# A change to a kernel

A Trainium2 kernel in Tile. Each change is traced through the code before it is run; then its result is given, and at the end why.

## The inputs

From the reference program:

~~~python
kernel_name = 'mk_conv_preact_d2_conv_nhwc768_6fa7ff'
def setup_inputs(seed: int = 0):
    np.random.seed(seed)
    _w = jnp.asarray
    def _rec_inputs():
        import jax
        import jax.numpy as jnp
        _gk = jax.random.key(seed)
        x = -0.0005963 + 1.001 * jax.random.normal(jax.random.fold_in(_gk, 1), (4, 32, 32, 768), jnp.float32)
        return x
    x = _rec_inputs()
    def _L0_conv_setup():
        import jax, jax.numpy as jnp
        import numpy as np
        NUM_HEADS = 12
        def _get_rel_pos(size: int, rel_pos: jnp.ndarray) -> jnp.ndarray:
            coords = jnp.arange(size)[:, None] - jnp.arange(size)[None, :] + (size - 1)
            return rel_pos[coords]
        key = jax.random.key(seed)
        ks = jax.random.split(key, 6)
        C = 768
        hd = C // NUM_HEADS
        H = W = 32
        x = jax.random.normal(ks[0], (4, H, W, C), dtype=jnp.float32)
        Wqkv = jax.random.normal(ks[1], (C, 3 * C), dtype=jnp.float32) * 0.02
        Wproj = jax.random.normal(ks[2], (C, C), dtype=jnp.float32) * 0.02
        bproj = jax.random.normal(ks[3], (C,), dtype=jnp.float32) * 0.02
        rel_pos_h = jax.random.normal(ks[4], (2 * H - 1, hd), dtype=jnp.float32) * 0.02
        rel_pos_w = jax.random.normal(ks[5], (2 * W - 1, hd), dtype=jnp.float32) * 0.02
        return {'x': x, 'Wqkv': Wqkv, 'Wproj': Wproj, 'bproj': bproj, 'rel_pos_h': rel_pos_h, 'rel_pos_w': rel_pos_w}
    _L0_conv_all = _L0_conv_setup()
    _L0_conv_in = {k: v for k, v in _L0_conv_all.items() if k in ('Wqkv', 'Wproj', 'bproj', 'rel_pos_h', 'rel_pos_w', )}
    del _L0_conv_all
    def _L1_conv_setup():
        import jax, jax.numpy as jnp
        import numpy as np
        NUM_HEADS = 12
        def _rel_index(size):
            return jnp.arange(size)[:, None] - jnp.arange(size)[None, :] + (size - 1)
        key = jax.random.key(seed)
        ks = jax.random.split(key, 7)
        B, H, W, C = (192, 14, 14, 768)
        d = C // NUM_HEADS
        L = 2 * 14 - 1
        return {'x': jax.random.normal(ks[0], (B, H, W, C), dtype=jnp.float32), 'qkv_w': jax.random.normal(ks[1], (3 * C, C), dtype=jnp.float32) * 0.02, 'qkv_b': jax.random.normal(ks[2], (3 * C,), dtype=jnp.float32) * 0.02, 'proj_w': jax.random.normal(ks[3], (C, C), dtype=jnp.float32) * 0.02, 'proj_b': jax.random.normal(ks[4], (C,), dtype=jnp.float32) * 0.02, 'rel_pos_h': jax.random.normal(ks[5], (L, d), dtype=jnp.float32) * 0.02, 'rel_pos_w': jax.random.normal(ks[6], (L, d), dtype=jnp.float32) * 0.02}
    _L1_conv_all = _L1_conv_setup()
    _L1_conv_in = {k: v for k, v in _L1_conv_all.items() if k in ('qkv_w', 'qkv_b', 'proj_w', 'proj_b', 'rel_pos_h', 'rel_pos_w', )}
    del _L1_conv_all
    return {
        "x": x,
        "L0_conv_Wqkv": _L0_conv_in["Wqkv"],
        "L0_conv_Wproj": _L0_conv_in["Wproj"],
        "L0_conv_bproj": _L0_conv_in["bproj"],
        "L0_conv_rel_pos_h": _L0_conv_in["rel_pos_h"],
        "L0_conv_rel_pos_w": _L0_conv_in["rel_pos_w"],
        "L1_conv_qkv_w": _L1_conv_in["qkv_w"],
        "L1_conv_qkv_b": _L1_conv_in["qkv_b"],
        "L1_conv_proj_w": _L1_conv_in["proj_w"],
        "L1_conv_proj_b": _L1_conv_in["proj_b"],
        "L1_conv_rel_pos_h": _L1_conv_in["rel_pos_h"],
        "L1_conv_rel_pos_w": _L1_conv_in["rel_pos_w"],
    }
~~~

## The kernel

This version passes the check below.

~~~python
from contextlib import ExitStack
import concourse.bass as bass
import concourse.tile as tile
from concourse import mybir
from concourse._compat import with_exitstack
FP = mybir.dt.float32
AF = mybir.ActivationFunctionType
ALU = mybir.AluOpType
ENGINES = {getattr(mybir.EngineType, e) for e in ("PE", "DVE", "Activation", "Pool", "SP")}
P = 128
B, HW, C = 4, 32, 768
S = HW * HW
NH, D = 12, 64
NC = C // P
NT = S // P
NG, GS = 32, C // 32
EPS = 1e-5
SCALE = D ** -0.5
HALF = 512
LAYERS = 2
NP = NH // 2
FULL = 2 * HW - 1
BIG = 3.0e38
NX, NY = 2 * NC, NC + NC // 2
TOP, LOW = slice(0, D), slice(D, P)
@with_exitstack
def attention_blocks(ctx: ExitStack, tc: tile.TileContext, a: dict, out: bass.AP):
    nc = tc.nc
    PSUM = bass.MemoryType.PSUM
    const = ctx.enter_context(tc.tile_pool(name="const", bufs=1))
    wpool = ctx.enter_context(tc.tile_pool(name="weights", bufs=1))
    wopool = ctx.enter_context(tc.tile_pool(name="wo", bufs=2))
    xpool = ctx.enter_context(tc.tile_pool(name="x", bufs=1))
    apool = ctx.enter_context(tc.tile_pool(name="attn", bufs=11))
    qkpool = ctx.enter_context(tc.tile_pool(name="qk", bufs=2))
    vpool = ctx.enter_context(tc.tile_pool(name="v", bufs=3))
    scpool = ctx.enter_context(tc.tile_pool(name="sc", bufs=6))
    tbpool = ctx.enter_context(tc.tile_pool(name="tb", bufs=3))
    ptpool = ctx.enter_context(tc.tile_pool(name="pt", bufs=2))
    relpool = ctx.enter_context(tc.tile_pool(name="rel", bufs=3))
    iopool = ctx.enter_context(tc.tile_pool(name="io", bufs=4))
    small = ctx.enter_context(tc.tile_pool(name="small", bufs=4))
    dram = ctx.enter_context(tc.tile_pool(name="scratch", bufs=1, space=bass.MemoryType.DRAM))
    dram2 = ctx.enter_context(tc.tile_pool(name="scratch2", bufs=2, space=bass.MemoryType.DRAM))
    ps_s = ctx.enter_context(tc.tile_pool(name="ps_s", bufs=2, space=PSUM))
    ps_m = ctx.enter_context(tc.tile_pool(name="ps_m", bufs=2, space=PSUM))
    mid = [dram.tile([C, S], FP, tag=f"mid{b}", name=f"mid{b}") for b in range(B)]
    srcs = [[a["x"][b] for b in range(B)], mid]
    dsts = [mid, [out[b] for b in range(B)]]
    images = [(l, b) for l in range(LAYERS) for b in range(B)]
    NI = len(images)
    NPAIR = NI * NP
    w_of, wo_of = {}, {}
    tiles = [xpool.tile([P, HALF], FP, tag=f"x{k}", name=f"x{k}") for k in range(NX + NY)]
    x_of, y_of = {0: tiles[:NX]}, {0: tiles[NX:]}
    def make_room(im):
        x, y = x_of[im - 1], y_of[im - 1]
        x_of[im] = spare(im - 1) + y[:3]
        y_of[im] = y[3:NC] + x[NC:]
    def spare(im):
        return y_of[im][NC:] + x_of[im][:NC]
    def load_x(im, c, i, to=None):
        l, b = images[im]
        to = x_of[im][i * NC + c] if to is None else to
        nc.sync.dma_start(
            out=to, in_=srcs[l][b][c * P : (c + 1) * P, i * HALF : (i + 1) * HALF]
        )
    def load_w(g, which):
        im, pair = divmod(g, NP)
        if which == 2:
            w = wpool.tile([P, NC, 2 * P], FP, tag="wv", name=f"wv_{g}")
            src = a[f"wv{images[im][0]}"][pair // 2]
        else:
            w = wpool.tile([P, NC, P], FP, tag=f"w{which}", name=f"w_{g}_{which}")
            src = a[f"wqk{images[im][0]}"][pair, which]
        w_of[g, which] = w
        nc.sync.dma_start(out=w, in_=src.rearrange("p (c o) -> p c o", c=NC))
    for c in range(NC):
        for i in range(2):
            load_x(0, c, i)
    for which in range(3):
        load_w(0, which)
    tabs = {}
    def load_table(l):
        tabs[l] = const.tile([P, 2, 2 * HW], FP, tag="tab", name=f"tab{l}")
        nc.gpsimd.memset(tabs[l], 0.0)
        for i, ax in enumerate("hw"):
            src = a[f"rel{ax}{l}"]
            nc.sync.dma_start(out=tabs[l][:, i, FULL - src.shape[1] : FULL], in_=src)
    def scale_table(l):
        tab = tabs[l]
        for i, ax in enumerate("hw"):
            n = a[f"rel{ax}{l}"].shape[1]
            if n < FULL:
                nc.gpsimd.tensor_copy(
                    tab[:, i, : FULL - n],
                    tab[:, i, FULL - n : FULL - n + 1].to_broadcast([P, FULL - n]),
                )
        nc.gpsimd.tensor_scalar(tab, tab, 1.0 / SCALE, None, ALU.mult)
        tabs[l] = tab.rearrange("p a r -> p (a r)")
    load_table(0)
    scale_table(0)
    bo = []
    for l in range(LAYERS):
        t = const.tile([P, NC], FP, tag=f"bo{l}", name=f"bo{l}")
        nc.sync.dma_start(out=t, in_=a[f"bo{l}"])
        bo.append(t)
    bqkv = const.tile([P, 3, NP], FP, tag="bqkv", name="bqkv")
    nc.sync.dma_start(out=bqkv, in_=a["bqkv1"].rearrange("p (k n) -> p k n", k=3))
    mv_of = {
        im: const.tile([P, NC, 2], FP, tag=f"mv{im}", name=f"mv_{im}") for im in range(NI)
    }
    half_stats = {}
    def stats(im, c, i, x):
        if i == 0:
            half_stats[im] = small.tile([P, 2, 6], FP, tag="st", name=f"st_{im}_{c}")
        st = half_stats[im]
        nc.vector.bn_stats(st[:, i, :], x)
        if i == 1:
            nc.vector.bn_aggr(mv_of[im][:, c, :], st.rearrange("p i s -> p (i s)"))
    def norm(im):
        per = dram2.tile([C, 2], FP, tag="per", name=f"per_{im}")
        back = dram2.tile([C, 2], FP, tag="back", name=f"back_{im}")
        g = small.tile([NG, 2, GS, 2], FP, tag="g", bufs=1, name=f"g_{im}")
        st = small.tile([NG, 2, 6], FP, tag="gst", bufs=1, name=f"gst_{im}")
        mv = small.tile([NG, 3, 2], FP, tag="gmv", bufs=1, name=f"gmv_{im}")
        nrm = small.tile([P, NC, 2], FP, tag="nrm", bufs=2, name=f"nrm_{im}")
        queue = nc.sync if im else nc.scalar
        def gather():
            queue.dma_start(out=per.rearrange("(c p) s -> p c s", p=P), in_=mv_of[im])
        def by_group():
            queue.dma_start(out=g[:, 0, :, :], in_=per.rearrange("(g k) s -> g k s", k=GS))
        def groups():
            for k in range(2):
                nc.vector.bn_stats(st[:, k, :], g[:, 0, :, k])
                nc.vector.bn_aggr(mv[:, k, :], st[:, k, :])
            nc.vector.tensor_scalar(mv[:, 2, 0:1], mv[:, 0, 1:2], mv[:, 1, 0:1], EPS, ALU.add, ALU.add)
            nc.scalar.activation(mv[:, 2, 1:2], mv[:, 2, 0:1], AF.Sqrt)
        def inverses():
            nc.vector.reciprocal(mv[:, 2, 0:1], mv[:, 2, 1:2])
            for k, x in enumerate((mv[:, 0, 0:1], mv[:, 2, 0:1])):
                nc.vector.tensor_copy(g[:, 1, :, k], x.to_broadcast([NG, GS]))
            queue.dma_start(out=back.rearrange("(g k) s -> g k s", k=GS), in_=g[:, 1, :, :])
        def spread():
            queue.dma_start(out=nrm, in_=back.rearrange("(c p) s -> p c s", p=P))
        def apply(c, i):
            x = x_of[im][i * NC + c]
            nc.vector.tensor_scalar(
                x, x, nrm[:, c, 0:1], nrm[:, c, 1:2], ALU.subtract, ALU.mult
            )
        return {1: gather, 2: by_group, 4: groups, 5: inverses, 7: spread}, apply
    qk_of, v_of, rel_of, t_of = {}, {}, {}, {}
    def plain(g):
        return g % NP == 0 or g == 1
    def add(to, t, x, bias=None):
        if bias is None:
            nc.vector.tensor_tensor(to, t, x, ALU.add)
        else:
            nc.vector.scalar_tensor_tensor(to, t, bias, x, ALU.add, ALU.add)
    def project_in(g, unit):
        im, pair = divmod(g, NP)
        xs, ys = x_of[im], y_of[im]
        if unit == 0:
            for which in range(2):
                tag = "qk"[which]
                qk_of[g, which] = qkpool.tile([P, S], FP, tag=tag, name=f"{tag}_{g}")
        if plain(g):
            which, i = divmod(unit, 2)
            w, x = w_of[g, which], xs[i * NC : (i + 1) * NC]
        else:
            w, x = (
                (w_of[g, 0], xs[:NC]), (w_of[g, 4], ys[NC:]),
                (w_of[g, 3], xs[NC:]), (w_of[g, 1], ys[:NC]),
            )[unit]
        t = ps_m.tile([P, 2, HALF], FP, tag="m", name=f"pj_{g}_{unit}")
        for c in range(len(x)):
            for a in range(2):
                rows = slice(a * D, (a + 1) * D)
                nc.tensor.matmul(
                    t[:, a, :], lhsT=w[rows, c, :], rhs=x[c][rows, :],
                    start=(c == 0), stop=(c == len(x) - 1),
                )
            if c < len(x) - 1:
                yield True
        q = [
            qk_of[g, 0][:, i * HALF : (i + 1) * HALF].rearrange("p (m a) -> p m a", a=4)
            for i in range(2)
        ]
        k = qk_of[g, 1].rearrange("p (a m) -> p a m", a=4)
        k = [k[:, :, i * P : (i + 1) * P] for i in range(2)]
        u = [t[:, a, :].rearrange("p (m a) -> p m a", a=4) for a in range(2)]
        t = [x.rearrange("p m a -> p a m") for x in u]
        bias = [None, None]
        if images[im][0]:
            bias = [bqkv[:, which, pair : pair + 1] for which in range(2)]
        if plain(g):
            to = k[i]
            if which == 0:
                to, t = q[i], u
            if images[im][0] == 0:
                nc.scalar.copy(to, t[0])
            else:
                nc.scalar.activation(to, t[0], AF.Identity, bias=bias[which])
            add(to, t[1], to)
        elif unit == 0:
            nc.scalar.copy(k[0], t[0])
            add(q[0], u[1], k[0].rearrange("p a m -> p m a"), bias[0])
        elif unit == 1:
            add(k[0], t[0], k[0])
            add(k[0], t[1], k[0])
        elif unit == 2:
            add(k[1], t[0], k[0])
            add(q[1], u[1], k[1].rearrange("p a m -> p m a"), bias[0])
        else:
            add(k[1], t[0], k[1], bias[1])
            add(k[0], t[0], k[0], bias[1])
            nc.vector.tensor_tensor(k[0], k[0], t[1], ALU.subtract)
        if unit in ((0, 1) if plain(g) else (0, 2)):
            (later if g else mid).append(lambda: positions(g, 1 if unit else 0))
        if g + 1 < NPAIR:
            if unit == (1 if plain(g) else 0):
                later.append(lambda: load_w(g + 1, 0))
            if unit == 3:
                early.append(lambda: load_w(g + 1, 1))
        yield True
    def sum_weights(g):
        w = w_of[g, 0], w_of[g, 1]
        w3 = w_of[g, 3] = wpool.tile([P, NC, P], FP, tag="w3", name=f"w_{g}_3")
        w4 = w_of[g, 4] = wpool.tile([P, NC // 2, P], FP, tag="w4", name=f"w_{g}_4")
        def first():
            nc.scalar.copy(w3[TOP], w[1][LOW])
        def second():
            nc.gpsimd.tensor_tensor(w3[TOP], w3[TOP], w[1][TOP], ALU.add)
            nc.gpsimd.tensor_tensor(w3[LOW], w3[TOP], w[0][TOP], ALU.subtract)
            nc.scalar.copy(w4[TOP], w3[LOW, :3])
            nc.scalar.copy(w4[LOW], w3[LOW, 3:])
            nc.gpsimd.tensor_tensor(w3[LOW], w[0][LOW], w3[LOW], ALU.subtract)
            nc.gpsimd.tensor_tensor(w[1][TOP], w[0][TOP], w[1][TOP], ALU.subtract)
        return first, second
    def sum_input(im, n):
        xs, ys = x_of[im], y_of[im]
        def of(c):
            return (xs[c], xs[NC + c], ys[c], ys[NC + c % 3]) if 0 <= c < NC else 4 * [None]
        a, b, y, z = of(n)
        if a is not None:
            nc.scalar.copy(y[LOW], b[TOP])
        a, b, y, z = of(n - 1)
        if a is not None:
            nc.gpsimd.tensor_tensor(y[TOP], b[LOW], y[LOW], ALU.subtract)
        a, b, y, z = of(n - 2)
        if a is not None:
            half = TOP if n - 2 < 3 else LOW
            nc.vector.tensor_tensor(z[half], y[TOP], a[TOP], ALU.add)
            if n - 2 < 3:
                nc.scalar.copy(y[LOW], z[TOP])
        a, b, y, z = of(n - 3)
        if a is not None:
            nc.vector.tensor_tensor(y[LOW], (y if n - 3 < 3 else z)[LOW], a[LOW], ALU.subtract)
        for c in range(3 * n - 18, 3 * n - 15) if n in (6, 7) else ():
            a, b, y, z = of(c)
            (nc.gpsimd if c in (0, 3, 4) else nc.vector).tensor_tensor(
                b[TOP], b[TOP], a[TOP], ALU.subtract
            )
    def project_values(g, i):
        im, pair = divmod(g, NP)
        xs, w = x_of[im], w_of[g, 2]
        if i == 0:
            for h in range(2):
                v_of[g + h] = vpool.tile([P, NT, P], FP, tag="v", name=f"v_{g + h}")
        t = ps_m.tile([P, 2, 2, 2 * P], FP, tag="m", name=f"pv_{g}_{i}")
        for k in range(2):
            at = 2 * (i % 2) + k
            for c in range(NC):
                for a in range(2):
                    rows = slice(a * D, (a + 1) * D)
                    nc.tensor.matmul(
                        t[:, a, k, :],
                        lhsT=xs[i // 2 * NC + c][rows, at * P : (at + 1) * P], rhs=w[rows, c, :],
                        start=(c == 0), stop=(c == NC - 1),
                    )
                if c % 2 and (k, c) != (1, NC - 1):
                    yield True
        for h in range(2):
            to = v_of[g + h][:, 2 * i : 2 * i + 2, :]
            cols = slice(h * P, (h + 1) * P)
            part = v_of[g + h][:, 2 * i + 4 : 2 * i + 6, :] if i < 2 and g else to
            if i < 2 or g == 0:
                nc.scalar.copy(part, t[:, 0, :, cols])
            else:
                nc.vector.tensor_tensor(to, t[:, 0, :, cols], to, ALU.add)
            nc.vector.tensor_tensor(to, t[:, 1, :, cols], part, ALU.add)
        if i == 3 and g + 2 < NPAIR:
            later.append(lambda: load_w(g + 2, 2))
        yield True
    def positions(g, i):
        l = images[g // NP][0]
        q = qk_of[g, 0]
        if i == 0:
            t_of[g] = dram2.tile([S, 2 * P], FP, tag="tdr", name=f"tdr_{g}")
        ps = ps_m.tile([P, 2, 4, P], FP, tag="m", name=f"tp_{g}_{i}")
        for j in range(4):
            for h in range(2):
                rows = slice(h * D, (h + 1) * D)
                at = 4 * i + j
                nc.tensor.matmul(
                    ps[:, h, j, :], lhsT=q[rows, at * P : (at + 1) * P], rhs=tabs[l][rows, :],
                    start=True, stop=True,
                )
        td = t_of[g]
        for k in range(2):
            if g + 1 < NPAIR:
                t = iopool.tile([P, 2, 2, P], FP, tag="res", name=f"t_{g}_{i}_{k}")
            else:
                t = spare(g // NP)[4 + 2 * i + k].rearrange("p (j h r) -> p j h r", j=2, h=2)
            nc.scalar.copy(t, ps[:, :, 2 * k : 2 * k + 2, :].rearrange("p h j r -> p j h r"))
            at = (2 * i + k) * 2 * P
            nc.scalar.dma_start(
                out=td[at : at + 2 * P, :].rearrange("(j p) r -> p j r", p=P),
                in_=t.rearrange("p j h r -> p j (h r)"),
            )
        if i == 1:
            later.append(lambda: diagonals(g))
    def diagonals(g):
        td = t_of[g]
        rel_of[g] = []
        for half in range(2):
            rel = relpool.tile([P, 2, 2, NT // 2, HW], FP, tag="rel", name=f"rel_{g}_{half}")
            rel_of[g].append(rel)
            for h in range(2):
                for ax in range(2):
                    for y in range(4):
                        step = P * 2 * P - (4 if ax == 0 else 0)
                        at = HW * y * 2 * P + h * P + HW - 1 + 2 * HW * ax - (y if ax == 0 else 0)
                        src = bass.AP(
                            td.tensor, td.offset + at + half * (NT // 2) * step,
                            [[2 * P - ax, HW], [step, NT // 2], [1, HW]],
                        )
                        (nc.scalar if h and not g else nc.sync).dma_start(
                            out=rel[32 * y : 32 * y + 32, h, ax, :, :], in_=src
                        )
    sc_of, st_of, tb_of, pt_of, attn_of = {}, {}, {}, {}, {}
    def biases(g, n):
        rel, m = rel_of[g][n // 4], n % 4
        for h in range(2):
            sc = scpool.tile([P, HW, HW], FP, tag="sc", name=f"sc_{g}_{n}_{h}")
            sc_of[g, n, h] = sc
            shape = [P, 4, 8, HW]
            nc.gpsimd.tensor_tensor(
                sc.rearrange("p (a k) (u l) -> p a l (k u)", a=4, l=8),
                rel[:, h, 0, m, :].unsqueeze(1).unsqueeze(2).to_broadcast(shape),
                rel[:, h, 1, m, :].rearrange("p (l a) -> p a l", a=4).unsqueeze(3).to_broadcast(shape),
                ALU.add,
            )
    def scores(g, n):
        q, k = qk_of[g, 0], qk_of[g, 1]
        ps = [ps_s.tile([P, S], FP, tag="s", name=f"s_{g}_{n}_{h}") for h in range(2)]
        for i in range(2):
            cols = slice(i * HALF, (i + 1) * HALF)
            for h in range(2):
                rows = slice(h * D, (h + 1) * D)
                nc.tensor.matmul(
                    ps[h][:, cols], lhsT=q[rows, n * P : (n + 1) * P], rhs=k[rows, cols],
                    start=True, stop=True,
                )
        scale = SCALE if g // NP < B else SCALE * SCALE
        st = small.tile([P, 3, 2], FP, tag="sm", name=f"sm_{g}_{n}")
        st_of[g, n] = st
        for h in range(2):
            sc = sc_of[g, n, h].rearrange("p k j -> p (k j)")
            nc.vector.tensor_tensor_reduce(
                out=sc, in0=ps[h], in1=sc, scale=-scale, scalar=BIG, op0=ALU.add, op1=ALU.min,
                accum_out=st[:, 0, h : h + 1],
            )
            nc.scalar.activation(
                sc, sc, AF.Exp, bias=st[:, 0, h : h + 1], scale=-1.0,
                accum_out=st[:, 1, h : h + 1],
            )
    def divide(g, n):
        st = st_of[g, n]
        nc.vector.reciprocal(st[:, 2, :], st[:, 1, :])
        for h in range(2):
            sc = sc_of[g, n, h].rearrange("p k j -> p (k j)")
            if h == 0:
                nc.gpsimd.tensor_scalar(sc, sc, st[:, 2, h : h + 1], 1.0, ALU.mult, ALU.mult)
            else:
                nc.scalar.activation(sc, sc, AF.Copy, scale=st[:, 2, h : h + 1])
    def turn(g, n):
        quarter, j = divmod(n, 2)
        for h in range(2):
            if j == 0:
                tb_of[h] = tbpool.tile([P, HW, 2, HW], FP, tag="tb", name=f"tb_{g}_{n}_{h}")
            tb = tb_of[h]
            nc.vector.transpose(tb[:, :, j, :], sc_of[g, n, h])
            if j == 1:
                td = dram2.tile([P, S * 2], FP, tag=f"td{h}", name=f"td_{g}_{n}_{h}")
                nc.sync.dma_start(out=td, in_=tb.rearrange("p k n i -> p (k n i)"))
                (behind if quarter % 2 else behind2).append(
                    lambda queue=None, h=h, td=td: read_back(g, quarter, h, td, queue)
                )
    def read_back(g, quarter, h, td, queue=None):
        pt = ptpool.tile([P, 4, NT, 2 * HW], FP, tag=f"pt{h}", name=f"pt_{g}_{quarter}_{h}")
        pt_of[g, quarter, h] = pt
        (queue or nc.sync).dma_start(
            out=pt.rearrange("p r k t -> p r (k t)"),
            in_=td.rearrange("(r j) (a t) -> (j a) r t", r=4, a=4),
        )
    def weigh(g, quarters):
        half, first = divmod(quarters[0], 2)
        if first == 0:
            attn_of[g, half] = apool.tile([P, HALF], FP, tag="attn", name=f"attn_{g}_{half}")
        n = len(quarters)
        av = ps_m.tile([P, S], FP, tag="m", name=f"av_{g}_{quarters[0]}")[:, : n * 2 * P]
        for at, quarter in enumerate(quarters):
            for k in range(NT):
                for h in range(2):
                    rows = slice(h * D, (h + 1) * D)
                    nc.tensor.matmul(
                        av[rows, at * 2 * P : (at + 1) * 2 * P], lhsT=v_of[g][:, k, rows],
                        rhs=pt_of[g, quarter, h][:, :, k, :], start=(k == 0), stop=(k == NT - 1),
                    )
        at = first * 2 * P
        to = attn_of[g, half][:, at : at + n * 2 * P].rearrange("p (q n r i) -> p q r n i", q=n, n=2, r=4)
        av = av.rearrange("p (q r n i) -> p q r n i", q=n, n=2, r=4)
        im, pair = divmod(g, NP)
        if images[im][0] == 0:
            nc.vector.tensor_copy(to, av)
        else:
            for q in range(n):
                nc.vector.tensor_scalar(to[:, q], av[:, q], bqkv[:, 2, pair : pair + 1], None, ALU.add)
    def cuts(im):
        return [0, NC // 2, NC] if im + 1 < NI else [0, NC // 2, NC - 1, NC]
    parts = [
        (im, p, o, i) for im in range(NI) for p in range(2 if im + 1 < NI else 1)
        for o in range(NC) for i in range(2)
    ]
    place = {part: at for at, part in enumerate(parts)}
    part_of, res_of = {}, {}
    fetched = [0, 0]
    def fetch(upto):
        while fetched[0] <= min(upto, len(parts) - 1):
            im, p, o, i = parts[fetched[0]]
            c0, c1 = cuts(im)[p : p + 2]
            if i == 0:
                w = wopool.tile([P, NC // 2, P], FP, tag="wo", name=f"wo_{im}_{p}_{o}")
                nc.sync.dma_start(
                    out=w[:, : c1 - c0, :],
                    in_=a[f"wo{images[im][0]}"][o][:, c0 * P : c1 * P].rearrange(
                        "p (c o) -> p c o", o=P
                    ),
                )
                for c in range(c0, c1):
                    wo_of[im, o, c] = w[:, c - c0, :]
            fetched[0] += 1
        while fetched[1] <= min(upto, len(parts) - 1):
            im, p, o, i = parts[fetched[1]]
            l, b = images[im]
            if (p, o, i) == (0, 0, 0) and im + 1 < NI:
                part_of[im] = dram2.tile([C, S], FP, tag="part", name=f"part_{im}")
            if im + 1 < NI or 2 * o + i < 4:
                res = iopool.tile([P, HALF], FP, tag="res", name=f"res_{im}_{p}_{o}_{i}")
            else:
                res = spare(im)[2 * o + i - 4]
            res_of[im, p, o, i] = res
            src = srcs[l][b] if p == 0 else part_of[im]
            nc.sync.dma_start(out=res, in_=src[o * P : (o + 1) * P, i * HALF : (i + 1) * HALF])
            fetched[1] += 1
    def fetch_last():
        l = images[NI - 1][0]
        src = a[f"wo{l}"].rearrange("o p (c k) -> c p o k", c=NC)
        for c in range(NC // 2, NC):
            w = wpool.tile([P, NC, P], FP, tag=("w0", "w1", "w3")[c - 3], name=f"w_last_{c}")
            nc.sync.dma_start(out=w, in_=src[c])
            for o in range(NC):
                wo_of[NI - 1, o, c] = w[:, o, :]
    def project_out(im, p, o, i):
        l, b = images[im]
        end = im + 1 == NI
        rows = slice(o * P, (o + 1) * P)
        cols = slice(i * HALF, (i + 1) * HALF)
        c0, c1 = cuts(im)[p : p + 2]
        t = ps_m.tile([P, S], FP, tag="m", name=f"o_{im}_{p}_{o}_{i}")[:, :HALF]
        for c in range(c0, c1):
            nc.tensor.matmul(
                t, lhsT=wo_of[im, o, c], rhs=attn_of[im * NP + c, i],
                start=(c == c0), stop=(c == c1 - 1),
            )
            if c < c1 - 1:
                yield True
        to = res_of[im, 0 if end else p, o, i]
        if p == 0:
            res = res_of[im, p, o, i]
            nc.vector.scalar_tensor_tensor(to, t, bo[l][:, o : o + 1], res, ALU.add, ALU.add)
        else:
            nc.vector.tensor_tensor(to, t, to, ALU.add)
        if p == 1 and l + 1 < LAYERS:
            stats(im + B, o, i, to)
        dst = (part_of[im] if p == 0 and not end else dsts[l][b])[rows, cols]
        if not end:
            early.append(lambda: nc.sync.dma_start(out=dst, in_=to))
        elif p == 2:
            nc.sync.dma_start(out=dst, in_=to)
        if i == 1 and (im, p, o, i) in place:
            if end and o > 1:
                fetch(place[im, p, o, i] + 4)
        yield True
    early, mid, later, behind, behind2 = [], [], [], [], []
    def run(todo):
        while todo:
            todo.pop(0)()
    def prepare(g):
        todo = [
            (project_in(g, unit), NC // 2 if unit == 1 and not plain(g) else NC)
            for unit in range(4) if g < NPAIR
        ]
        if g % 2:
            return todo + [(project_values(g - 1, i), NC) for i in (2, 3)]
        return todo + [(project_values(g, i), NC) for i in (0, 1) if g < NPAIR]
    def put_out(im, p, groups):
        c0, c1 = cuts(im)[p : p + 2]
        return [(project_out(im, p, at // 2, at % 2), c1 - c0) for at in groups]
    def take(groups, n):
        while groups and n > 0:
            group, count = groups[0]
            if next(group, None) is None:
                groups.pop(0)
            else:
                groups[0] = (group, count - 1)
                n -= 1
        while groups and groups[0][1] == 0:
            for _ in groups.pop(0)[0]:
                pass
    with tc.manual_schedule(engines=ENGINES):
        for c in range(NC):
            for i in range(2):
                stats(0, c, i, x_of[0][i * NC + c])
        stages, apply = norm(0)
        for n in sorted(stages):
            stages[n]()
        for i in range(2):
            for c in range(NC):
                apply(c, i)
        todo = prepare(0)
        take(todo, 2 * NC)
        mid.pop(0)()
        take(todo, NC)
        mid.pop(0)()
        later.pop()()
        take(todo, 2 * NC)
        run(early)
        run(later)
        biases(0, 0)
        scores(0, 0)
        divide(0, 0)
        biases(0, 1)
        units = [(g, n) for g in range(NPAIR) for n in range(NT)]
        for at, (g, n) in enumerate(units):
            im, pair = divmod(g, NP)
            end = im + 1 == NI
            if n == 0:
                shares = [6, 6, 0, 6, 12, 6, 0, 12] if g + 1 >= NPAIR or plain(g + 1) else [9, 6, 0, 6, 6, 6, 0, 12]
                ins = (todo if at == 0 else []) + prepare(g + 1)
                if pair < 3:
                    if at == 0:
                        shares = [12, 6, 0, 6, 12, 6, 0, 0]
                    todo = ins + (put_out(im - 1, 1, range(4 * pair, 4 * pair + 4)) if im else [])
                elif pair < NP - 1:
                    todo = ins + put_out(im, 0, range(4 * pair - 12, 4 * pair - 8))
                    if pair == 3 and not end:
                        stages, apply = norm(im + 1)
                else:
                    todo = ins + put_out(im, 0, range(8, 12))
                    if end:
                        fetch_last()
                        todo += put_out(im, 1, range(12)) + put_out(im, 2, range(0, 12, 2))
                        shares = [6, 6, 0, 6, 6, 2, 0, 4]
            if pair == 4 and not end:
                if n == 0:
                    make_room(im + 1)
                for c in range(3 * n - 3, 3 * n) if 1 <= n <= 4 else ():
                    load_x(im + 1, c % NC, c // NC)
            if (im, pair) == (B - 1, 4) and n in (5, 7):
                (load_table if n == 5 else scale_table)(1)
            run(early)
            early, later = later, early
            upto = 4 * (pair % 3) + 3
            if n == 5 and (im, pair) >= (0, 3):
                fetch(place[((im, 0) if pair >= 3 else (im - 1, 1)) + divmod(upto, 2)])
            ask = [divmod(g + 3, NP)] if n == 1 else []
            if im == 0 and pair < 3:
                ask = [(0, 2 * pair + n // 4)] if n in (1, 4) else []
            for im2, c in ask if im < B else ():
                for i in range(2):
                    if im2 + 1 < B:
                        x = iopool.tile([P, HALF], FP, tag="res", name=f"x_{im2 + 1}_{c}_{i}")
                        load_x(im2 + 1, c, i, x)
                        later.append(lambda im=im2 + 1, c=c, i=i, x=x: stats(im, c, i, x))
            if at + 2 < len(units):
                biases(*units[at + 2])
            if at + 1 < len(units):
                scores(*units[at + 1])
            run(behind)
            behind, behind2 = behind2, behind
            if pair == 3 and n in stages and not end:
                stages[n]()
            share = shares[n]
            first = 3 if n == NT - 1 else 2 if end and pair == NP - 1 and n in (3, 4) else 0
            first = min(first, share)
            take(todo, first)
            share -= first
            turn(g, n)
            if at + 1 < len(units):
                divide(*units[at + 1])
            if pair == 4 and not end:
                for c in {2: (0, 1), 4: (2, 3), 6: (4, 5, 6), 7: range(7, NX)}.get(n, ()):
                    apply(c % NC, c // NC)
            if g + 2 < NPAIR and not plain(g + 2) and n in (6, 7):
                if n == 6:
                    sums = sum_weights(g + 2)
                sums[n - 6]()
            if pair == NP - 1 and not end:
                sum_input(im + 1, n)
            elif g == 0 or pair == 0 and n == 0:
                sum_input(im, n if g == 0 else NT)
            elif g == 1 and n == 0:
                sum_input(0, NT)
            take(todo, share)
            if n == 6:
                weigh(g, (0, 1))
            elif n == 2 and g:
                weigh(g - 1, (2, 3))
        for read in behind:
            read(nc.scalar)
        take(todo, 12)
        for quarter in (2, 3):
            weigh(NPAIR - 1, (quarter,))
        todo = put_out(NI - 1, 2, range(1, 12, 2))
        take(todo, len(todo))
def kernel(
    x, L0_conv_Wqkv, L0_conv_Wproj, L0_conv_bproj, L0_conv_rel_pos_h, L0_conv_rel_pos_w,
    L1_conv_qkv_w, L1_conv_qkv_b, L1_conv_proj_w, L1_conv_proj_b, L1_conv_rel_pos_h,
    L1_conv_rel_pos_w,
):
    import concourse.bacc as bacc
    import numpy as np
    from concourse.bass_utils import run_bass_kernel_spmd
    def by_pair(w):
        w = w.reshape(NC, P, 3, NP, P)[:, :, :2]
        return w.transpose(3, 2, 1, 0, 4).reshape(NP, 2, P, NC * P)
    def by_two(w):
        w = w[:, 2 * C :].reshape(NC, P, NP // 2, 2 * P)
        return w.transpose(2, 1, 0, 3).reshape(NP // 2, P, NC * 2 * P)
    def by_output(w):
        return w.reshape(NC, P, NC, P).transpose(2, 1, 0, 3).reshape(NC, P, NC * P)
    def table(r):
        r = np.asarray(r)[::-1].T
        return np.concatenate([r, r], axis=0)
    arrays = {
        "x": np.asarray(x).reshape(B, S, C).transpose(0, 2, 1),
        "wqk0": by_pair(np.asarray(L0_conv_Wqkv)),
        "wqk1": by_pair(np.asarray(L1_conv_qkv_w).T),
        "wv0": by_two(np.asarray(L0_conv_Wqkv)),
        "wv1": by_two(np.asarray(L1_conv_qkv_w).T),
        "wo0": by_output(np.asarray(L0_conv_Wproj)),
        "wo1": by_output(np.asarray(L1_conv_proj_w).T),
        "bqkv1": np.asarray(L1_conv_qkv_b).reshape(3 * NP, P).T,
        "bo0": np.asarray(L0_conv_bproj).reshape(NC, P).T,
        "bo1": np.asarray(L1_conv_proj_b).reshape(NC, P).T,
        "relh0": table(L0_conv_rel_pos_h),
        "relw0": table(L0_conv_rel_pos_w),
        "relh1": table(L1_conv_rel_pos_h),
        "relw1": table(L1_conv_rel_pos_w),
    }
    arrays = {n: np.ascontiguousarray(v) for n, v in arrays.items()}
    nc = bacc.Bacc("TRN2", target_bir_lowering=False, num_devices=1)
    aps = {n: nc.dram_tensor(f"in_{n}", v.shape, FP, kind="ExternalInput").ap() for n, v in arrays.items()}
    out = nc.dram_tensor("out", (B, C, S), FP, kind="ExternalOutput").ap()
    with tile.TileContext(nc) as tc:
        attention_blocks(tc, aps, out)
    r = run_bass_kernel_spmd(nc, [{f"in_{n}": v for n, v in arrays.items()}], core_ids=[0])
    got = r.results[0]["out"]
    return np.ascontiguousarray(got.transpose(0, 2, 1)).reshape(B, HW, HW, C)
~~~

## The check

Each version is built for the chip and then run in the instruction-level simulator with its race detector on. The run must end, and the outputs must be finite and agree with the reference within bounds. A version can fail by a data race, a semaphore race, a deadlock, NaN or inf, wrong values, a read of memory that it has not written, or a refusal by the build. The simulator fills memory that was never written with NaN and refuses most reads of bytes that still belong to an earlier tile. Tile gives a tile its slot at its first write; tiles of one tag take their slots in the order in which the code first writes them, while other ready work may be reordered; a deadlock over slots is found when the kernel is built.

## Change 1, to the kernel above

~~~diff
--- before.py
+++ after.py
@@ -37,7 +37,8 @@
     scpool = ctx.enter_context(tc.tile_pool(name="sc", bufs=6))
     tbpool = ctx.enter_context(tc.tile_pool(name="tb", bufs=3))
     ptpool = ctx.enter_context(tc.tile_pool(name="pt", bufs=2))
-    relpool = ctx.enter_context(tc.tile_pool(name="rel", bufs=3))
+    rel0pool = ctx.enter_context(tc.tile_pool(name="rel0", bufs=3))
+    rel1pool = ctx.enter_context(tc.tile_pool(name="rel1", bufs=2))
     iopool = ctx.enter_context(tc.tile_pool(name="io", bufs=4))
     small = ctx.enter_context(tc.tile_pool(name="small", bufs=4))
     dram = ctx.enter_context(tc.tile_pool(name="scratch", bufs=1, space=bass.MemoryType.DRAM))
@@ -166,18 +167,19 @@
                 qk_of[g, which] = qkpool.tile([P, S], FP, tag=tag, name=f"{tag}_{g}")
         if plain(g):
             which, i = divmod(unit, 2)
-            w, x = w_of[g, which], xs[i * NC : (i + 1) * NC]
+            w, x = 2 * [w_of[g, which]], xs[i * NC : (i + 1) * NC]
         else:
+            w0, w1, w3 = w_of[g, 0], w_of[g, 1], w_of[g, 3]
             w, x = (
-                (w_of[g, 0], xs[:NC]), (w_of[g, 4], ys[NC:]),
-                (w_of[g, 3], xs[NC:]), (w_of[g, 1], ys[:NC]),
+                ((w0, w0), xs[:NC]), ((w0, w3[:, 3:]), ys[NC:]),
+                ((w3, w0), xs[NC:]), ((w1, w1), ys[:NC]),
             )[unit]
         t = ps_m.tile([P, 2, HALF], FP, tag="m", name=f"pj_{g}_{unit}")
         for c in range(len(x)):
             for a in range(2):
                 rows = slice(a * D, (a + 1) * D)
                 nc.tensor.matmul(
-                    t[:, a, :], lhsT=w[rows, c, :], rhs=x[c][rows, :],
+                    t[:, a, :], lhsT=w[a][rows, c, :], rhs=x[c][rows, :],
                     start=(c == 0), stop=(c == len(x) - 1),
                 )
             if c < len(x) - 1:
@@ -205,6 +207,7 @@
         elif unit == 0:
             nc.scalar.copy(k[0], t[0])
             add(q[0], u[1], k[0].rearrange("p a m -> p m a"), bias[0])
+            sum_weights_last(g)
         elif unit == 1:
             add(k[0], t[0], k[0])
             add(k[0], t[1], k[0])
@@ -218,25 +221,25 @@
         if unit in ((0, 1) if plain(g) else (0, 2)):
             (later if g else mid).append(lambda: positions(g, 1 if unit else 0))
         if g + 1 < NPAIR:
-            if unit == (1 if plain(g) else 0):
+            if unit == (1 if plain(g) else 2):
                 later.append(lambda: load_w(g + 1, 0))
             if unit == 3:
                 early.append(lambda: load_w(g + 1, 1))
         yield True
     def sum_weights(g):
-        w = w_of[g, 0], w_of[g, 1]
+        w0, w1 = w_of[g, 0], w_of[g, 1]
         w3 = w_of[g, 3] = wpool.tile([P, NC, P], FP, tag="w3", name=f"w_{g}_3")
-        w4 = w_of[g, 4] = wpool.tile([P, NC // 2, P], FP, tag="w4", name=f"w_{g}_4")
         def first():
-            nc.scalar.copy(w3[TOP], w[1][LOW])
+            nc.scalar.copy(w3[TOP], w1[LOW])
         def second():
-            nc.gpsimd.tensor_tensor(w3[TOP], w3[TOP], w[1][TOP], ALU.add)
-            nc.gpsimd.tensor_tensor(w3[LOW], w3[TOP], w[0][TOP], ALU.subtract)
-            nc.scalar.copy(w4[TOP], w3[LOW, :3])
-            nc.scalar.copy(w4[LOW], w3[LOW, 3:])
-            nc.gpsimd.tensor_tensor(w3[LOW], w[0][LOW], w3[LOW], ALU.subtract)
-            nc.gpsimd.tensor_tensor(w[1][TOP], w[0][TOP], w[1][TOP], ALU.subtract)
+            nc.gpsimd.tensor_tensor(w3[TOP], w3[TOP], w1[TOP], ALU.add)
+            nc.gpsimd.tensor_tensor(w3[LOW], w3[TOP], w0[TOP], ALU.subtract)
+            nc.gpsimd.tensor_tensor(w1[TOP], w0[TOP], w1[TOP], ALU.subtract)
         return first, second
+    def sum_weights_last(g):
+        w0, w3 = w_of[g, 0], w_of[g, 3]
+        nc.scalar.copy(w0[TOP, :3], w3[LOW, :3])
+        nc.gpsimd.tensor_tensor(w0[LOW], w0[LOW], w3[LOW], ALU.subtract)
     def sum_input(im, n):
         xs, ys = x_of[im], y_of[im]
         def of(c):
@@ -296,7 +299,8 @@
         l = images[g // NP][0]
         q = qk_of[g, 0]
         if i == 0:
-            t_of[g] = dram2.tile([S, 2 * P], FP, tag="tdr", name=f"tdr_{g}")
+            t_of[g] = dram2.tile([S, P], FP, tag="tdr", name=f"tdr_{g}")
+            rel_of[g] = [None, None, rel1pool.tile([P, 2, NT, HW], FP, tag="rel1", name=f"rel1_{g}")]
         ps = ps_m.tile([P, 2, 4, P], FP, tag="m", name=f"tp_{g}_{i}")
         for j in range(4):
             for h in range(2):
@@ -306,49 +310,46 @@
                     ps[:, h, j, :], lhsT=q[rows, at * P : (at + 1) * P], rhs=tabs[l][rows, :],
                     start=True, stop=True,
                 )
-        td = t_of[g]
-        for k in range(2):
-            if g + 1 < NPAIR:
-                t = iopool.tile([P, 2, 2, P], FP, tag="res", name=f"t_{g}_{i}_{k}")
-            else:
-                t = spare(g // NP)[4 + 2 * i + k].rearrange("p (j h r) -> p j h r", j=2, h=2)
-            nc.scalar.copy(t, ps[:, :, 2 * k : 2 * k + 2, :].rearrange("p h j r -> p j h r"))
-            at = (2 * i + k) * 2 * P
-            nc.scalar.dma_start(
-                out=td[at : at + 2 * P, :].rearrange("(j p) r -> p j r", p=P),
-                in_=t.rearrange("p j h r -> p j (h r)"),
-            )
+        if g + 1 < NPAIR:
+            t = iopool.tile([P, 4, 2, D], FP, tag="res", name=f"t_{g}_{i}")
+        else:
+            t = spare(g // NP)[4 + i].rearrange("p (j h r) -> p j h r", j=4, h=2)
+        nc.scalar.copy(t, ps[:, :, :, D:].rearrange("p h j r -> p j h r"))
+        nc.scalar.dma_start(
+            out=t_of[g][i * HALF : (i + 1) * HALF, :].rearrange("(j p) r -> p j r", p=P),
+            in_=t.rearrange("p j h r -> p j (h r)"),
+        )
+        def rows_axis():
+            rel = rel_of[g][i] = rel0pool.tile([P, 2, 4, HW], FP, tag="rel0", name=f"rel0_{g}_{i}")
+            for j in range(4):
+                for y in range(4):
+                    of, at = slice(32 * y, 32 * y + 32), HW - 1 - 4 * (4 * i + j) - y
+                    nc.scalar.copy(rel[of, :, j, :], ps[of, :, j, at : at + HW])
+        last.append(rows_axis)
         if i == 1:
             later.append(lambda: diagonals(g))
     def diagonals(g):
         td = t_of[g]
-        rel_of[g] = []
-        for half in range(2):
-            rel = relpool.tile([P, 2, 2, NT // 2, HW], FP, tag="rel", name=f"rel_{g}_{half}")
-            rel_of[g].append(rel)
-            for h in range(2):
-                for ax in range(2):
-                    for y in range(4):
-                        step = P * 2 * P - (4 if ax == 0 else 0)
-                        at = HW * y * 2 * P + h * P + HW - 1 + 2 * HW * ax - (y if ax == 0 else 0)
-                        src = bass.AP(
-                            td.tensor, td.offset + at + half * (NT // 2) * step,
-                            [[2 * P - ax, HW], [step, NT // 2], [1, HW]],
-                        )
-                        (nc.scalar if h and not g else nc.sync).dma_start(
-                            out=rel[32 * y : 32 * y + 32, h, ax, :, :], in_=src
-                        )
+        for h in range(2):
+            for y in range(4):
+                src = bass.AP(
+                    td.tensor, td.offset + HW * y * P + h * D + HW - 1,
+                    [[P - 1, HW], [P * P, NT], [1, HW]],
+                )
+                (nc.scalar if h and not g else nc.sync).dma_start(
+                    out=rel_of[g][2][32 * y : 32 * y + 32, h, :, :], in_=src
+                )
     sc_of, st_of, tb_of, pt_of, attn_of = {}, {}, {}, {}, {}
     def biases(g, n):
-        rel, m = rel_of[g][n // 4], n % 4
+        rel0, rel1 = rel_of[g][n // 4][:, :, n % 4, :], rel_of[g][2][:, :, n, :]
         for h in range(2):
             sc = scpool.tile([P, HW, HW], FP, tag="sc", name=f"sc_{g}_{n}_{h}")
             sc_of[g, n, h] = sc
             shape = [P, 4, 8, HW]
             nc.gpsimd.tensor_tensor(
                 sc.rearrange("p (a k) (u l) -> p a l (k u)", a=4, l=8),
-                rel[:, h, 0, m, :].unsqueeze(1).unsqueeze(2).to_broadcast(shape),
-                rel[:, h, 1, m, :].rearrange("p (l a) -> p a l", a=4).unsqueeze(3).to_broadcast(shape),
+                rel0[:, h, :].unsqueeze(1).unsqueeze(2).to_broadcast(shape),
+                rel1[:, h, :].rearrange("p (l a) -> p a l", a=4).unsqueeze(3).to_broadcast(shape),
                 ALU.add,
             )
     def scores(g, n):
@@ -503,7 +504,7 @@
             if end and o > 1:
                 fetch(place[im, p, o, i] + 4)
         yield True
-    early, mid, later, behind, behind2 = [], [], [], [], []
+    early, mid, later, last, behind, behind2 = [], [], [], [], [], []
     def run(todo):
         while todo:
             todo.pop(0)()
@@ -546,6 +547,7 @@
         mid.pop(0)()
         later.pop()()
         take(todo, 2 * NC)
+        run(last)
         run(early)
         run(later)
         biases(0, 0)
@@ -557,7 +559,7 @@
             im, pair = divmod(g, NP)
             end = im + 1 == NI
             if n == 0:
-                shares = [6, 6, 0, 6, 12, 6, 0, 12] if g + 1 >= NPAIR or plain(g + 1) else [9, 6, 0, 6, 6, 6, 0, 12]
+                shares = [6, 6, 0, 6, 12, 6, 0, 12] if g + 1 >= NPAIR or plain(g + 1) else [6, 9, 0, 6, 6, 6, 0, 12]
                 ins = (todo if at == 0 else []) + prepare(g + 1)
                 if pair < 3:
                     if at == 0:
@@ -610,20 +612,24 @@
             turn(g, n)
             if at + 1 < len(units):
                 divide(*units[at + 1])
+            run(last)
             if pair == 4 and not end:
                 for c in {2: (0, 1), 4: (2, 3), 6: (4, 5, 6), 7: range(7, NX)}.get(n, ()):
+                    if n == 7 and c % 2 == 0:
+                        take(todo, 3)
+                        share -= 3
                     apply(c % NC, c // NC)
             if g + 2 < NPAIR and not plain(g + 2) and n in (6, 7):
                 if n == 6:
-                    sums = sum_weights(g + 2)
-                sums[n - 6]()
+                    combine = sum_weights(g + 2)
+                combine[n - 6]()
+            take(todo, share)
             if pair == NP - 1 and not end:
                 sum_input(im + 1, n)
-            elif g == 0 or pair == 0 and n == 0:
-                sum_input(im, n if g == 0 else NT)
-            elif g == 1 and n == 0:
-                sum_input(0, NT)
-            take(todo, share)
+            elif g == 0:
+                sum_input(0, n)
+            elif g == 1 and n == 0 or pair == 0 and n == 0:
+                sum_input(im, NT)
             if n == 6:
                 weigh(g, (0, 1))
             elif n == 2 and g:
~~~

### Trace

1. The diff, hunk by hunk.
 - Pools: `rel` (3 bufs) becomes `rel0` (3) and `rel1` (2).
 - `project_in`: `w` becomes a pair indexed by `a`. Unit 1 reads `w0` and `w3[:, 3:]`; unit 2 reads `w3` and `w0`. `sum_weights_last(g)` is called after unit 0, and `load_w(g + 1, 0)` moves to unit 2.
 - `sum_weights`: tag `w4` goes. Two of its steps, the copy of `w3[LOW, :3]` and the subtraction of `w3[LOW]` from `w0[LOW]`, move and write `w0` in place.
 - `positions`: `tdr` halves and one `res` tile holds the `D:` columns. `rel1` is made here, and `rows_axis`, which reads the PSUM tile `ps`, is deferred to `last`.
 - `diagonals` keeps only the second axis; `biases` reads `rel0` and `rel1`.
 - `run(last)` is added in the prologue and after `divide`.
 - `shares` starts 6, 9 instead of 9, 6. `take` splits among the `apply` calls, and `sum_input` moves after `take`.

2. Space. `rel` took 3 × 2048 = 6144 B per partition. `rel0` is 3 × 1024 and `rel1` is 2 × 2048, 7168 B together. `w4` frees 3·128·4 = 1536 B, so the total falls by 512 B. The `res` tile `[P, 4, 2, D]` is 2048 B, as before.

3. Weights. Does unit 1 read what `w4` held? `nc.scalar.copy(w0[TOP, :3], w3[LOW, :3])` supplies the upper half, and `w3[LOW, 3:]` the lower. `w1[TOP]` takes `w0[TOP]` in `second`, before that overwrite. Unit 2 needs `w0[LOW] - w3[LOW]`, which the gpsimd line writes. All operands are SBUF, legal for ScalarE and GPSIMD. The algebra is unchanged.

4. `w0` reload. On a non-plain group, unit 2 ends at n=1. A `later` item runs two steps on, at n=3, when unit 3 reads only `w1`. `load_w(.., 1)` runs at n=4 and `sum_weights` starts at n=6. The single `w0` slot is free in time.

5. Diagonals. Row pitch is P=128, and q-row 32y+x of tile n sits at `(n*128+32y+x)*128`. The source steps `P - 1` per x and begins at `h*D + HW - 1`, so column 31−x+j of the second table is read. For x=31 the columns are 0..31, and for x=0 they are 31..62, inside 64. For the first axis, `at = 31 - 4n - y` runs from 31 (n=0, y=0) down to 0 (n=7, y=3), also in bounds. ScalarE may read PSUM, and partitions 32y match on both sides.

6. How long does `ps` live now? Before, both readers of `ps` were traced inside `positions`. Now `rows_axis` also reads it, and is traced only at `run(last)`. `ps_m` has two bufs of tag "m", each `[P, 2, 4, P]` fp32 = 4096 B, two banks. With `ps_s` (2 × 2 banks), all eight banks are used, so no third slot exists.

7. In the main loop, positions from unit 0 or 1/2 run at n=2 and n=3. `run(last)` follows in each step, and `first` is 0 there. At most one `tp` tile is held before its readers are traced, so this part closes.

8. The prologue by hand, g=0 (plain), tag "m":
 - `take(todo, 2 * NC)`: `pj_0_0`, `pj_0_1`, both evacuated in their epilogues.
 - `mid.pop(0)()`: `tp_0_0` takes a slot; `last` holds rows_axis(0).
 - `take(todo, NC)`: `pj_0_2` takes the other slot and is evacuated.
 - `mid.pop(0)()`: `tp_0_1` needs a slot. If slots are handed out freely it gets the one `pj_0_2` left; `last` now holds two closures.
 - `later.pop()()`: diagonals(0), no tag "m".
 - `take(todo, 2 * NC)`: `pj_0_3` needs a slot, then `pv_0_0`.
 - only then `run(last)`.
 At `pj_0_3` both slots belong to `tp_0_0` and `tp_0_1`, neither of which can be released before its `rows_axis` copies.

9. Can those copies run first? They are `nc.scalar.copy(rel[of, :, j, :], ps[...])` on ScalarE. Earlier in code order, on the same engine, stands the `pj_0_3` epilogue `nc.scalar.copy(to, t[0])` (layer 0, plain). That copy waits for the `pj_0_3` matmuls, which wait for a slot, which waits for rows_axis behind the copy. The Trainium skill gives ScalarE a strict FIFO queue. The block is under `tc.manual_schedule(engines=ENGINES)` naming all five engines, which reads as keeping each engine's code order. The cycle closes. Strict rotation of slots gives the same, one allocation earlier: `tp_0_1` would wait on `tp_0_0`.

10. Might `rel0` relieve it? It has three free slots, but the order on ScalarE is the obstacle, so it does not matter.

11. Remaining: `shares` 6, 9. At pair 4, n=0 now completes only unit 0. At n=1 `load_x(im + 1, c, 0)` for c=0..2 is traced before `take`. `make_room` made `x_of[im+1][0:3]` equal to `spare(im)[:3]`, which is `y_of[im][NC:]`. Unit 1 at n=1 reads `ys[NC:]`, the same three tiles, now holding the next image. Formerly unit 1 finished at n=0. Pair 5's q and k would be wrong in value for every image but the last. The dependency is ordered, so it is no race.

12. The split takes at pair 4, n=7: share 12, less first 3, less 3 each at c=8 and c=10, leaves 3. The total is kept.

13. Ranking. The slot cycle of steps 8 and 9 is met in the prologue, when the kernel is built and before any value is computed. The overwritten `z` tiles of step 11 would give wrong values, but only in a kernel that builds. The forecast is a deadlock over the "m" slots of `ps_m`; if the scheduler could lift the `rows_axis` copies, wrong values would be next.

Verdict before the run: it deadlocks (chance of passing: 3 in 100).

### Result

The version deadlocked.

~~~text
DeadlockException: Deadlock detected!
Tile pj_0_3_307 (needed by I-308, InstMatmult from kernel.py::181) is waiting for a slot of tag 'm' of pool 'ps_m' (bufs=2); all of that tag's slots are held by tp_0_0_260, tp_0_1_287.
Tile w_1_1_387 (needed by I-388, InstDMACopy from kernel.py::78) is waiting for a slot of tag 'w1' of pool 'weights' (bufs=1); all of that tag's slots are held by w_0_1_146.
If the tiles on a line above must be live at the same time, raise bufs= for their tag or give some of them another tag.
  line 683, in kernel: with tile.TileContext(nc) as tc:
~~~

## Trying a fix

Steps 8 and 9 found this: `pj_0_3_307` lacks an `m` slot because `tp_0_0_260` and `tp_0_1_287` await `run(last)`; `w_1_1_387` likely waits behind it on `w_0_1_146`. Move `run(last)` before the take. Step 11's overwrite is also real: `shares` must finish unit 1 at n=0.

~~~diff
--- before.py
+++ after.py
@@ -547,6 +547,6 @@
         mid.pop(0)()
         later.pop()()
+        run(last)
         take(todo, 2 * NC)
-        run(last)
         run(early)
         run(later)
@@ -560,5 +560,5 @@
             end = im + 1 == NI
             if n == 0:
-                shares = [6, 6, 0, 6, 12, 6, 0, 12] if g + 1 >= NPAIR or plain(g + 1) else [6, 9, 0, 6, 6, 6, 0, 12]
+                shares = [6, 6, 0, 6, 12, 6, 0, 12] if g + 1 >= NPAIR or plain(g + 1) else [9, 6, 0, 6, 6, 6, 0, 12]
                 ins = (todo if at == 0 else []) + prepare(g + 1)
                 if pair < 3:
~~~

Both position tiles gain their last readers before `pj_0_3`, so its slot can be freed. Shares 9 and 6 still total 15, but unit 1 reads the three spare tiles before their reload at n=1. Tile space is unchanged, and `sum_weights_last` still precedes unit 1. The remaining risk is a hidden ordering or value fault in the moved weight sums or deferred copies; the main loop's slots close by count, so a pass is likely. Chance of passing: 86 in 100.

The patched version passed the check.

The pass confirms that the two hunks together suffice; neither ran alone, and nothing ran on a chip. The patch cures the slot cycle for the check and gives up the deferral past `pj_0_3` and the change's 6, 9 split. That `shares` "must finish unit 1 at n=0" holds only while the `load_x` steps start at n=1: unit 1 need only read before the load. Starting the `load_x` steps at n=2 would also serve, by the code.

## Why change 1 failed

The rule, from the notes on slots and the code, is that a slot is freed only after its tile's last reader. Where an engine's code order is kept, as under `manual_schedule` here, a deferred reader therefore has to stand ahead of whatever, on its own engine, waits for that slot directly or through another engine's work. Before the change, both readers of `ps` stood inside `positions`.

Step 11's rule is that a tile named in two lists holds what was last written to it in code order. Unit 1's share at n=0 protected it.

On a chip. The build stops while the instructions are being ordered, so no program exists and nothing reaches a chip.

The trace in hindsight. The forecast was right. Steps 8 and 9 decided it. The result settles step 8's "If slots are handed out freely": they are, since `tp_0_1` got a slot while `tp_0_0` held one. Step 9's alternative of strict rotation therefore does not arise, and its reading of `manual_schedule` remains an inference, which the results fit.

Step 11 was never tested alone, since the patched version mends it together with the prologue. By the code it stands: with shares 6, 9, `load_x` at n=1 fills `y_of[im][NC:]` before unit 1 reads it.

To carry over. When a change defers a reader of a PSUM tile into a queue run later, count in the prologue as well as the loop how many such tiles are held when the next tile of that tag is requested, and check which engine's order the deferred reader stands in.
